# A change to a kernel

A Trainium2 kernel in raw Bass. Each change is traced through the code before it is run; then its result is given, and at the end why.

## The inputs

The reference program's inputs, by name, type and shape:

~~~text
L0_attn_hidden_states: float32 [4, 256, 256]
L0_attn_position_ids: int32 [4, 256]
L0_attn_q_w: float32 [256, 256]
L0_attn_k_w: float32 [256, 256]
L0_attn_v_w: float32 [256, 256]
L0_attn_o_w: float32 [256, 256]
L0_attn_W1: float32 [32, 8, 8]
L0_attn_b1: float32 [32, 1, 8]
L0_attn_ttt_norm_weight: float32 [32, 8]
L0_attn_ttt_norm_bias: float32 [32, 8]
L0_attn_ttt_lr_weight: float32 [32, 1, 256]
L0_attn_ttt_lr_bias: float32 [32, 1]
L0_attn_learnable_token_idx: float32 [16]
L0_attn_post_norm_weight: float32 [256]
L0_attn_post_norm_bias: float32 [256]
L0_ffn_router_gate: float32 [8, 256]
L0_ffn_expert_gate_up: float32 [8, 256, 256]
L0_ffn_expert_down: float32 [8, 128, 256]
~~~

## The kernel

This version passes the check below. Parts that the changes do not touch are left out, as marked.

~~~python
import concourse.bass as bass
from concourse import mybir
from contextlib import ExitStack
F32 = mybir.dt.float32
U32 = mybir.dt.uint32
ALU = mybir.AluOpType
ACT = mybir.ActivationFunctionType
AX = mybir.AxisListType
P = 128
B, L, HS = 4, 256, 256
NH, HD, K = 32, 8, 16
NG = 8
GT = L // NG
KC = HS // P
HH = P // HD
C1 = HD + 1
NE, NI = 8, 128
NF = 2 * B
NS = NF * NE // 2
FIRST_HALF = [0, 2, 2, 3, 3, 3, 3, 3]
SLOTS = [0, 4, 4, 4, 4, 4, 4, 4]
SMALL_WIDTHS = dict(ident=P, gam_row=HS, w0=C1 * HD, gam=HD, bet=HD, lrb=1, lti=K, inv=K, bet_row=HS, iota=NE, bmask=4,
                    cmask=4, mask_tok=GT, mask_last=GT, post_w=KC, post_b=KC, sel=P)
SMALL, SMALL_N = {}, 0
for name, width in SMALL_WIDTHS.items():
    SMALL[name] = (SMALL_N, width)
    SMALL_N += width
EARLY_N = SMALL["bet_row"][0]
EPS, EPS_IN = 1e-6, 1e-5
F32R = mybir.dt.float32r
TOP = 0xFFFFF000
BR = P + 1
RT = NH + NE
def build(nc, x_bt_d, small_d, wkv_d, wq_d, wlrt_d, gup_d, down_d, wo_d, out_d):
    wblk_d = nc.dram_tensor("w_blocks", [B * KC * BR, P], F32, kind="Internal")
    with ExitStack() as ctx:
        def sb(name, shape, dt=F32):
            return ctx.enter_context(nc.sbuf_tensor(name, shape, dt))
        def sem(name):
            return ctx.enter_context(nc.semaphore(name))
        bank = [ctx.enter_context(nc.psum_tensor(f"bank{i}", [P, 512], F32)) for i in range(8)]
# ... lines 42 to 51 left out
        def part(name):
            a, n = SMALL[name]
            return small[:, a:a + n]
# ... lines 55 to 77 left out
        mask = sb("mask", [P, GT])
# ... lines 79 to 83 left out
        KP = sb("KP", [P, 2, C1, GT])
        KT = sb("KT", [P, 2, GT, C1])
        QP = sb("QP", [P, 2, GT, HD])
# ... lines 87 to 92 left out
        T = sb("T", [P, 5, HD * K])
        S = sb("S", [P, 3, K])
# ... lines 95 to 99 left out
        W = bank[3][:, P:P + HD * C1]
# ... lines 101 to 104 left out
        sgpad = sb("sgpad", [P, 2, NH, B, HD])
        dW = sb("dW", [P, C1 * HD])
        A = sb("A", [P, 2, 4, KC * B * GT])
        wblk = sb("wblk", [P, 2, B * KC, P])
        mx = sb("mx", [P, NF, 8])
        mi = sb("mi", [P, NF, 8], U32)
        mif = sb("mif", [P, NF, 2])
        gap = sb("gap", [P, NF])
        s12 = sb("s12", [P, 2, NF])
        oh = sb("oh", [P, 2, NF, NE])
        wexp = sb("wexp", [P, NF, NE])
        gate = sb("gate", [P, 2, 2, NI])
        upw = sb("upw", [P, 2, 2, NI])
        hh = sb("hh", [P, 2, 2, NI])
        hT = sb("hT", [P, 2, 2, P])
        G = sb("G", [P, NF, HS])
# ... lines 121 to 138 left out
        def flat(a):
            return a.rearrange("p a b c -> p (a b c)") if len(a.shape) == 4 else a.rearrange("p a b -> p (a b)")
# ... lines 141 to 151 left out
        S_ = {n: sem("s_" + n) for n in names.split()}
        ROWS = slice(0, P)
        block = ctx.enter_context(nc.Block())
        def f_bank(f):
            return 2 + f % 4
        @block.sync
        def _(sp):
# ... lines 159 to 170 left out
            def save_w(j):
                sp.wait_ge(S_["wrow"], j + 1)
                if j:
                    sp.wait_ge(S_["w_loaded"], 16 * j)
                sp.dma_start(bass.AP(wblk_d, 0, [[HD * P + HD, P], [P, HD], [1, HD]]),
                             wrow[:, 0:HD * HD].rearrange("p (c d) -> p c d", d=HD)).then_inc(S_["w_saved"], 16)
            def load_w(j):
                sp.wait_ge(S_["w_saved"], 16 * (j + 1))
                if j >= 2:
                    sp.wait_ge(S_["z0"], j - 1)
                sp.dma_start(wblk[:, j % 2, :, :],
                             bass.AP(wblk_d, 0, [[P, P], [BR * P, B * KC], [1, P]])).then_inc(S_["w_loaded"], 16)
            def save_b(j):
                if j:
                    sp.wait_ge(S_["b_saved"], 64 * j)
                else:
                    sp.wait_ge(S_["xnT"], 5)
                for b in range(B):
                    sp.dma_start(biasr[j % 4:j % 4 + 1, j // 4, :].rearrange("p (h b d) -> p b h d", b=B, d=HD)[:, b],
                                 wrow[b * NH:b * NH + NH, HD * HD:]).then_inc(S_["b_saved"], 16)
# ... lines 191 to 203 left out
            for f in range(0, NF, 2):
                sp.wait_ge(S_["fin"], f + 2)
                sp.dma_start(out_d[:, f:f + 2, :], G[:, f:f + 2, :]).then_inc(S_["out"], 16)
            sp.wait_ge(S_["out"], 16 * NF // 2)
        @block.gpsimd
        def _(pool):
            mask_bc = mask[:, :].unsqueeze(1).broadcast_to([P, KC * B, GT])
            def mask_scores(j, i):
                pool.wait_ge(S_["scored"], 4 * j + i)
                scores = A[:, j % 2, i - 1, :].rearrange("p (h t) -> p h t", t=GT)
                pool.tensor_tensor(scores, scores, mask_bc, ALU.mult).then_inc(S_["masked"], 1)
# ... lines 215 to 219 left out
            def link(ins):
                n[0] += 1
                ins.then_inc(S_["pool0"], 1)
                pool.wait_ge(S_["pool0"], n[0])
            def centre(full, tree, m):
                v = full.rearrange("p (m d) -> p m d", d=HD)
                t4 = tree.rearrange("p (m d) -> p m d", d=4)
                link(pool.tensor_tensor(t4, v[:, :, 0:4], v[:, :, 4:8], ALU.add))
                link(pool.tensor_tensor(t4[:, :, 0:2], t4[:, :, 0:2], t4[:, :, 2:4], ALU.add))
                link(pool.tensor_tensor(t4[:, :, 0:1], t4[:, :, 0:1], t4[:, :, 1:2], ALU.add))
                link(pool.tensor_scalar(t4[:, :, 0:1], t4[:, :, 0:1], -1.0 / HD, 0.0, ALU.mult, ALU.add))
                return pool.tensor_tensor(v, v, t4[:, :, 0:1].broadcast_to([P, m, HD]), ALU.add)
# ... lines 232 to 234 left out
            def normalise_input(first, end, count):
                pool.wait_ge(S_["rin"], count)
                for j in range(first, end):
                    pool.tensor_scalar(xn[:, j, :], x_bt[:, j, :], mv[:, j, 0:1], rstd_in[:, j:j + 1],
                                       ALU.subtract, ALU.mult).then_inc(S_["xn"], 1)
            def bias_targets(j):
                pool.wait_ge(S_["pair_done"] if j else S_["pair0T"], j or 1)
                q = QP[:, j % 2, :, :]
                pool.tensor_tensor(q, q, gb[:, :].unsqueeze(1).broadcast_to([P, GT, HD]), ALU.add).then_inc(S_["targets"], 1)
            def masked_queries(j):
                pool.wait_ge(S_["qchc"], 2 + 2 * (j // 4))
                if j >= 2:
                    pool.wait_ge(S_["sc"], 4 * (j - 1))
                for h in range(4):
                    pool.tensor_scalar(xqm[:, j % 2, :, :, h, :], xqT[:, :, :, GT * j:GT * j + GT],
                                       cmask[:, h:h + 1], 0.0, ALU.mult, ALU.add).then_inc(S_["queries"], 1)
            def hidden_product(i):
                pool.wait_ge(S_["gact"], 3 * (i + 1))
                if i >= 2:
                    pool.wait_ge(S_["hTp"], i - 1)
                pool.tensor_tensor(hh[:, i % 2, :, :], gate[:, i % 2, :, :], upw[:, i % 2, :, :],
                                   ALU.mult).then_inc(S_["h"], 1)
            def half_scale(u):
                for k in range(2):
                    pool.wait_ge(S_["zc"], 4 * u + 4)
                    if u:
                        pool.wait_ge(S_["yn"], 2 * (k + 1))
                    pool.tensor_tensor(zg[:, k, :].rearrange("p (b c) -> p b c", c=HS),
                                       zc[:, u, 512 * k:512 * k + 512].rearrange("p (b c) -> p b c", c=HS),
                                       gam_row.unsqueeze(1).broadcast_to([P, 2, HS]), ALU.mult).then_inc(S_["zg"], 1)
            def pad_grads(j):
                pool.wait_ge(S_["sgT"], j + 1)
                if j >= 2:
                    pool.wait_ge(S_["z"], 2 * (j - 1))
                for hf in range(KC):
                    heads = slice(HH * hf, HH * hf + HH)
                    pool.tensor_tensor(sgpad[:, j % 2, heads, :, :],
                                       sgT[:, :].rearrange("p (h d) -> p h d", d=HD)[:, heads].unsqueeze(2)
                                       .broadcast_to([P, HH, B, HD]),
                                       bmask.unsqueeze(1).unsqueeze(3).broadcast_to([P, HH, B, HD]),
                                       ALU.mult).then_inc(S_["sgp"], 1)
            def residual(f):
                pool.wait_ge(S_["res"], f + 1)
                pool.tensor_tensor(G[:, f, :], G[:, f, :], x_tok[:, f, :], ALU.add).then_inc(S_["fin"], 1)
            def lower_half(n):
                full, hi, lo = splits[n]
                pool.wait_ge(S_["hi"], n + 1)
                for c in range(0, 2048, 512):
                    pool.tensor_tensor(lo[:, c:c + 512].bitcast(F32R), full[:, c:c + 512], hi[:, c:c + 512],
                                       ALU.subtract).then_inc(S_["split"], 1)
            bias_targets(0)
            normalise_input(1, 4, 2)
            normalise_input(4, 8, 3)
            pool.wait_ge(S_["small2"], 16)
            bias_targets(1)
            lower_half(0)
            masked_queries(0)
            lower_half(1)
            pool.wait_ge(S_["mask"], 1)
            mask_scores(0, 1)
            lower_half(2)
            masked_queries(1)
            for i in range(2, 5):
                mask_scores(0, i)
            def query_bias(n):
                pool.wait_ge(S_["rowsc"], 4)
                for i in range(n, n + 2):
                    rows = xqb[:, i // B, i % B, :]
                    pool.tensor_tensor(rows, rows, bet_row, ALU.add).then_inc(S_["xqb"], 1)
            slot = 0
            for j in range(1, NG):
                if j == 6:
                    half_scale(0)
                if j > 1:
                    mask_scores(j, 1)
                    hidden_product(slot)
                    mask_scores(j, 2)
                    pad_grads(j - 1)
                    mask_scores(j, 3)
                    hidden_product(slot + 1)
                else:
                    mask_scores(1, 1)
                    pad_grads(0)
                    mask_scores(1, 2)
                    mask_scores(1, 3)
                    hidden_product(slot)
                mask_scores(j, 4)
                if j + 1 < NG:
                    masked_queries(j + 1)
                    bias_targets(j + 1)
                for i in range(slot + 1 if j == 1 else slot + 2, slot + SLOTS[j]):
                    hidden_product(i)
                if j < 5:
                    query_bias(2 * (j - 1))
                slot += SLOTS[j]
            pad_grads(NG - 1)
            for i in range(slot, NS):
                hidden_product(i)
                if i == slot:
                    half_scale(1)
            pool.wait_ge(S_["xt"], 16)
            for f in range(NF):
                residual(f)
        @block.scalar
        def _(act):
            act.dma_start(x_bt[P // 2:P, 0, :], x_bt_d[P // 2:P, 0, :]).then_inc(S_["x_0"], 16)
# ... lines 341 to 343 left out
            def input_std(n, first, end):
                act.wait_ge(S_["var"], n + 1)
                if n == 0:
                    act.wait_ge(S_["dve0"], 3)
                act.activation(std_in[:, first:end], mv[:, first:end, 1], ACT.Sqrt,
                               bias=eps_in[:, 0:1]).then_inc(S_["std"], 1)
            def xn_out0():
                act.wait_ge(S_["xnT"], 1)
                act.copy(xnT[:, :, 0, :], bank[4][:, 0:KC * P].rearrange("p (k t) -> p k t", k=KC)).then_inc(S_["xnTc"], 1)
            def xn_out(banks, count, first, end):
                for k in range(KC):
                    act.wait_ge(S_["xnT"], count + k)
                    act.copy(xnT[:, k, first:end, :].rearrange("p j t -> p (j t)"),
                             bank[banks[k]][:, 0:P * (end - first)]).then_inc(S_["xnTc"], 1)
            def keys_out(n, banks, first, end):
                for hf in range(KC):
                    act.wait_ge(S_["kch"], 2 * n + hf + 1)
                    act.copy(xkT[:, hf, first:end, :].rearrange("p j t -> p (j t)"),
                             bank[banks[hf]][:, P * (first % 4):P * (first % 4) + P * (end - first)]).then_inc(S_["kchc"], 1)
            def queries_out(u):
                for hf in range(KC):
                    act.wait_ge(S_["qch"], 2 * u + hf + 1)
                    act.copy(xqT[:, hf, :, P * u:P * u + P].rearrange("p b (j t) -> p j b t", t=GT),
                             bank[hf][:, :].rearrange("p (j b t) -> p j b t", j=4, b=B)).then_inc(S_["qchc"], 1)
            def rates(n, first, end):
                act.wait_ge(S_["etaT"], n + 1)
                if n == 0:
                    act.wait_ge(S_["small"], 16)
                act.activation(sig[:, GT * first:GT * end], eta[:, GT * first:GT * end], ACT.Sigmoid,
                               bias=lrb).then_inc(S_["sig"], 1)
            def query_rows(u):
                for i in range(2 * u, 2 * u + 2):
                    act.wait_ge(S_["rows"], i + 1)
                    act.copy(xqb[:, u, :, P * (i % 2):P * (i % 2) + P],
                             bank[4 + 2 * (i % 2)][:, :].rearrange("p (b c) -> p b c", b=B)).then_inc(S_["rowsc"], 1)
            def high_half(n):
                act.wait_ge(S_["top"], n + 1)
                act.copy(splits[n][1].bitcast(F32R), tops[n]).then_inc(S_["hi"], 1)
            def scores_out(j, i):
                act.wait_ge(S_["sc"], 4 * j + i)
                act.activation(A[:, j % 2, i - 1, :], bank[2][:, 0:256], ACT.Identity,
                               bias=one[:, 0:1]).then_inc(S_["scored"], 1)
            def step_std(n):
                act.wait_ge(S_["vrc"], n + 1)
                act.activation(sv[:, 0, :], sxx[:, :], ACT.Sqrt, bias=eps[:, 0:1], scale=1.0 / HD).then_inc(S_["rstd"], 1)
            def expert_slot(i):
                f, e = divmod(i, 4)
                if i < NS:
                    bk = bank[4 + i % 2][:, :].rearrange("p (e g i) -> p e g i", e=2, g=2)
                    act.wait_ge(S_["gu"], i + 1)
                    if i >= 2:
                        act.wait_ge(S_["h"], i - 1)
                    act.activation(gate[:, i % 2, :, :], bk[:, :, 0, :], ACT.Silu).then_inc(S_["gact"], 1)
                    for r in range(2):
                        act.activation(upw[:, i % 2, r, :], bk[:, r, 1, :], ACT.Copy,
                                       scale=wexp[:, f, 2 * e + r:2 * e + r + 1]).then_inc(S_["gact"], 1)
                if 1 <= i <= NS:
                    act.wait_ge(S_["hTp"], i)
                    if i >= 3:
                        act.wait_ge(S_["y"], i - 2)
                    act.copy(hT[:, (i - 1) % 2, :, :].rearrange("p e t -> p (e t)"), bank[6][:, 0:2 * P]).then_inc(S_["hT"], 1)
                if i >= 5 and e == 1:
                    act.wait_ge(S_["y"], i - 1)
                    act.activation(G[:, f - 1, :], bank[7][:, 0:HS], ACT.Silu).then_inc(S_["g"], 1)
            def preload_sqrt(n):
                act.activation(warm[:, n:n + 1], eps[:, :], ACT.Sqrt)
            def half_out(u):
                if u:
                    act.wait_ge(S_["zv"], 2)
                views = (zsq.rearrange("p w (k h d) -> p (w k) h d", k=2, d=HD),
                         x_bt[:, 4 * u:4 * u + 4, :].rearrange("p b (h d) -> p b h d", d=HD))
                for view, func in zip(views, (ACT.Square, ACT.Copy)):
                    for k in range(2):
                        if func == ACT.Square:
                            act.wait_ge(S_["z"], 8 * u + 6 + k + 1)
                        act.activation(view[:, :, HH * k:HH * k + HH, :].rearrange("p b h d -> p h b d"),
                                       bank[k][:, :].rearrange("p (h b d) -> p h b d", b=B, d=HD), func
                                       ).then_inc(S_["zc"], 1)
            def norm_z(u):
                for k in range(2):
                    act.wait_ge(S_["zv"], 2 * u + k + 1)
                    act.activation(zs[:, k, :], zv[:, k, :], ACT.Sqrt, bias=eps[:, 0:1], scale=1.0 / HD).then_inc(S_["zs"], 1)
            def norm_o(u):
                for k in range(2):
                    act.wait_ge(S_["ov"], 2 * u + k + 1)
                    act.activation(osd[:, 2 * k:2 * k + 2], omv[:, 2 * k:2 * k + 2, 1], ACT.Sqrt,
                                   bias=eps[:, 0:1]).then_inc(S_["os"], 1)
            def post_rows(f):
                act.wait_ge(S_["yTp"], f + 1)
                for k in range(KC):
                    act.activation(yT[:, f // B, k, :, f % B, :],
                                   bank[f_bank(f)][:, P * k:P * k + P].rearrange("p (j t) -> p j t", t=GT), ACT.Identity,
                                   scale=post_w[:, k:k + 1], bias=post_b[:, k:k + 1]).then_inc(S_["yT"], 1)
# ... lines 437 to 444 left out
            keys_out(0, (0, 1), 0, 4)
            step_std(1)
            xn_out((2, 4), 4, 4, 8)
            high_half(0)
            queries_out(0)
            rates(1, 1, NG)
            high_half(1)
            keys_out(1, (0, 1), 4, 8)
            act.wait_ge(S_["gap"], 1)
            act.activation(s12[:, 0, :], gap[:, :], ACT.Sigmoid).then_inc(S_["s12"], 1)
            act.activation(s12[:, 1, :], gap[:, :], ACT.Sigmoid, scale=-1.0).then_inc(S_["s12"], 1)
            preload_sqrt(1)
            act.wait_ge(S_["hi"], 2)
            scores_out(0, 1)
            step_std(2)
            high_half(2)
            scores_out(0, 2)
            scores_out(0, 3)
            query_rows(0)
            scores_out(0, 4)
            queries_out(1)
            query_rows(1)
            scores_out(1, 1)
            slot = 0
            for j in range(1, NG):
                if j > 1:
                    step_std(2 * j)
                if j == 5:
                    half_out(0)
                scores_out(j, 2)
                scores_out(j, 3)
                if j == 1:
                    act.wait_ge(S_["wx"], 1)
                    expert_slot(0)
                else:
                    expert_slot(slot + 1)
                scores_out(j, 4)
                for i in range(slot + 1 if j == 1 else slot + 2, slot + FIRST_HALF[j]):
                    expert_slot(i)
                preload_sqrt(2 * j)
                step_std(2 * j + 1)
                for i in range(slot + FIRST_HALF[j], slot + SLOTS[j]):
                    expert_slot(i)
                slot += SLOTS[j]
                if j + 1 < NG:
                    scores_out(j + 1, 1)
                    expert_slot(slot)
                    preload_sqrt(2 * j + 1)
            act.wait_ge(S_["small2"], 16)
            norm_z(0)
            expert_slot(slot)
            half_out(1)
            norm_o(0)
            norm_z(1)
            for i in range(slot + 1, NS):
                expert_slot(i)
            post_rows(0)
            expert_slot(NS)
            post_rows(1)
            norm_o(1)
            post_rows(2)
            post_rows(3)
            expert_slot(NS + 1)
            for f in range(4, NF):
                post_rows(f)
        @block.vector
        def _(v):
            n0 = [0]
            def link(ins, semaphore=S_["dve0"], count=n0):
                count[0] += 1
                ins.then_inc(semaphore, 1)
                v.wait_ge(semaphore, count[0])
# ... lines 517 to 519 left out
            def input_stats(sem_name, first, end):
                v.wait_ge(S_[sem_name], 16 if first else 32)
                for j in range(first, end):
                    ins = v.bn_stats(stats[:, j, :], x_bt[:, j, :])
                link(ins)
                for j in range(first, end):
                    ins = v.bn_aggr(mv[:, j, :], stats[:, j, :])
                ins.then_inc(S_["var"], 1)
            def input_rstd(n, first, end):
                v.wait_ge(S_["std"], n + 1)
                v.reciprocal(rstd_in[:, first:end], std_in[:, first:end]).then_inc(S_["rin"], 1)
# ... lines 531 to 533 left out
            v.tensor_scalar(xn[:, 0, :], x_bt[:, 0, :], mv[:, 0, 0:1], rstd_in[:, 0:1],
                            ALU.subtract, ALU.mult).then_inc(S_["xn0"], 1)
            v.wait_ge(S_["small"], 16)
            v.tensor_tensor(g2[:, :], gam, gam, ALU.mult)
# ... lines 538 to 550 left out
            def token_rates():
                link(v.tensor_tensor(tok[:, :], inv, lti, ALU.add))
                link(v.tensor_scalar(tok[:, :], tok[:, :], 0.0, None, ALU.max))
                link(v.tensor_scalar(ntok[:, :], tok[:, K - 1:K], -1.0 / HD, None, ALU.mult))
            def score_masks():
                v.wait_ge(S_["small2"], 16)
                v.tensor_scalar(mask2[:, :], mask_last, tok[:, K - 1:K], None, ALU.mult)
                link(v.tensor_tensor(mask[:, :].rearrange("p (m t) -> p m t", t=K),
                                     mask_tok.rearrange("p (m t) -> p m t", t=K),
                                     tok[:, :].unsqueeze(1).broadcast_to([P, 2, K]), ALU.mult))
                v.tensor_tensor(mask[:, :], mask[:, :], mask2[:, :], ALU.add).then_inc(S_["mask"], 1)
            rows_out = bank[7][:, 0:NG * RT].rearrange("p (j e) -> p j e", e=RT)
            def rates_to_pairs(n, first, end):
                v.wait_ge(S_["eta"], n + 1)
                v.transpose(eta[:, GT * first:GT * end].rearrange("p (j t) -> p j t", t=GT),
                            rows_out[:, first:end, 0:NH]).then_inc(S_["etaT"], 1)
            def keys_by_token(ring, rows):
                return v.transpose(KT[:, ring, :, 0:HD].rearrange("p t c -> p c t"), rows.rearrange("p (h c) -> p c h", c=HD))
            def keys_by_channel(ring, rows):
                return v.transpose(KP[:, ring, 0:HD, :], rows.rearrange("p (h c) -> p c h", c=HD))
            def targets_by_token(ring, rows):
                return v.transpose(QP[:, ring, :, :].rearrange("p t c -> p c t"), rows.rearrange("p (h c) -> p c h", c=HD))
            def group_to_pairs(ring, bk):
                keys_by_channel(ring, bk[:, 0:256])
                keys_by_token(ring, bk[:, 0:256])
                return targets_by_token(ring, bk[:, 256:512])
            r0 = [0]
            def route_gap():
                v.wait_ge(S_["eta"], 2)
                logits = rows_out[:, :, NH:RT]
                for f in range(NF):
                    ins = v.max(mx[:, f, :], logits[:, f, :])
                link(ins, S_["rdve"], r0)
                v.tensor_tensor(gap[:, :], mx[:, :, 0], mx[:, :, 1], ALU.subtract).then_inc(S_["gap"], 1)
                for f in range(NF):
                    ins = v.max_index(mi[:, f, :], mx[:, f, :], logits[:, f, :])
                link(ins, S_["rdve"], r0)
                link(v.tensor_copy(mif[:, :, :], mi[:, :, 0:2]), S_["rdve"], r0)
            def route_weights():
                for k in range(2):
                    link(v.tensor_tensor(oh[:, k, :, :], iota.unsqueeze(1).broadcast_to([P, NF, NE]),
                                         mif[:, :, k:k + 1].broadcast_to([P, NF, NE]), ALU.is_equal), S_["rdve"], r0)
                v.wait_ge(S_["s12"], 2)
                for k in range(2):
                    link(v.tensor_tensor(oh[:, k, :, :], oh[:, k, :, :],
                                         s12[:, k, :].unsqueeze(2).broadcast_to([P, NF, NE]), ALU.mult), S_["rdve"], r0)
                v.tensor_tensor(wexp[:, :, :], oh[:, 0, :, :], oh[:, 1, :, :], ALU.add).then_inc(S_["wx"], 1)
            OPS = 18
            def minibatch(j, ring, m, fill, last=False):
                n = j * 2 + m
                kt = KT[:, ring, K * m:K * m + K, :]
# ... lines 602 to 605 left out
                chain = S_["chain"]
                done = lambda k: v.wait_ge(chain, n * OPS + k)
                td = lambda a: a.rearrange("p (t d) -> p t d", d=HD)
                b3 = lambda a: a.unsqueeze(2).broadcast_to([P, K, HD])
# ... lines 610 to 681 left out
                v.scalar_tensor_tensor(out=W, in0=dW[:, :], scalar=ntok[:, 0:1], in1=W,
                                       op0=ALU.mult, op1=ALU.add).then_inc(S_["w"], 1)
            def upper_half(n):
                if n < 2:
                    v.wait_ge(S_[f"gup{n}"], 16)
                else:
                    v.wait_ge(S_["xnTc"], 5)
                if n == 2:
                    v.wait_ge(S_["hi"], 1)
                elif n == 0:
                    v.wait_ge(S_["xn"], 7)
                full = splits[n][0]
                v.tensor_scalar(tops[n].bitcast(U32), full.bitcast(U32), TOP, None, ALU.bitwise_and).then_inc(S_["top"], 1)
            def group(j, ring, late=None, last=False):
                def next_pairs(i):
                    if i == 0 and not last:
                        v.wait_ge(S_["pair"], j + 1)
                        first = isinstance(j, int) and j == 1
                        group_to_pairs(1 - ring, bank[5 if first else 2]).then_inc(S_["pair_done"], 1)
                    if late and i == 1:
                        late()
                minibatch(j, ring, 0, next_pairs)
                minibatch(j, ring, 1, lambda i: None, last)
                gradients_out(j)
            def gradients_out(j):
                if not isinstance(j, int) or j:
                    v.wait_ge(S_["sgp"], 2 * j)
                v.transpose(sgT[:, :].rearrange("p (h d) -> p d h", d=HD),
                            sgb[:, :, :].rearrange("p d t -> p (d t)")).then_inc(S_["sgT"], 1)
            def half_variance(u):
                for k in range(2):
                    v.wait_ge(S_["zc"], 4 * u + 2)
                    v.tensor_reduce(zv[:, k, :], zsq[:, k, :].rearrange("p (a d) -> p a d", d=HD), AX.X,
                                    ALU.add).then_inc(S_["zv"], 1)
# ... lines 716 to 733 left out
            def half_normalise(u):
                p0 = post_count
                for k in range(2):
                    v.wait_ge(S_["os"], 2 * u + k + 1)
                    link(v.reciprocal(ors[:, 2 * k:2 * k + 2], osd[:, 2 * k:2 * k + 2]), S_["post0"], p0)
                    for b in range(2):
                        i = 2 * k + b
                        v.tensor_scalar(yn[:, u, i, :], o[:, k, HS * b:HS * b + HS], omv[:, i, 0:1], ors[:, i:i + 1],
                                        ALU.subtract, ALU.mult).then_inc(S_["yn"], 1)
            def gate_rows():
                for f in range(NF):
                    v.wait_ge(S_["o"], f + 1)
                    v.wait_ge(S_["g"], f + 1)
                    v.tensor_tensor(G[:, f, :], bank[f_bank(f)][:, 256:512], G[:, f, :], ALU.mult).then_inc(S_["res"], 1)
# ... lines 748 to 761 left out
            def second_fills(i):
                if i == 0:
                    v.wait_ge(S_["pair"], 1)
                    group_to_pairs(1, bank[6]).then_inc(S_["pair_done"], 1)
                elif i == 1:
                    score_masks()
                    upper_half(0)
                else:
                    upper_half(1)
                    rates_to_pairs(1, 1, NG)
# ... lines 772 to 775 left out
            v.wait_ge(S_["keys0"], 1)
            minibatch(0, 0, 0, first_fills)
            minibatch(0, 0, 1, second_fills)
            gradients_out(0)
            route_gap()
            v.wait_ge(S_["sig"], 2)
            def routes_and_inputs():
                route_weights()
                upper_half(2)
            group(1, 1, routes_and_inputs)
            with v.Fori(0, 4, 2) as i:
                group(i + 2, 0)
                group(i + 3, 1)
            group(6, 0)
            group(7, 1, last=True)
            half_variance(0)
            half_out_rows(0)
# ... lines 793 to 798 left out
        def _(pe):
# ... lines 800 to 803 left out
            def xn_channels(banks, first, end):
                for k in range(KC):
                    for j in range(first, end):
                        pe.wait_ge(S_["xn"], j)
                        ins = pe.transpose(bank[banks[k]][:, P * (j - first):P * (j - first) + P], xn[:, j, P * k:P * k + P], ident)
                    ins.then_inc(S_["xnT"], 1)
            def channels(w, banks, u, name, first=0, end=4):
                for hf in range(KC):
                    for k in range(KC):
                        ins = pe.matmul(bank[banks[hf]][:, P * first:P * end], w[:, k, P * hf:P * hf + P],
                                        xnT[:, k, 4 * u + first:4 * u + end, :].rearrange("p j t -> p (j t)"),
                                        start=(k == 0), stop=(k == KC - 1))
                    ins.then_inc(S_[name], 1)
            def rates(first, end):
                for j in range(first, end):
                    for k in range(KC):
                        ins = pe.matmul(bank[7][:, RT * j:RT * j + RT], xnT[:, k, j, :], wlrt[:, k, :],
                                        start=(k == 0), stop=(k == KC - 1))
                ins.then_inc(S_["eta"], 1)
            def pair_rows(j, bk):
                for hf in range(KC):
                    pe.transpose(bk[:, P * hf:P * hf + P], xkT[:, hf, j, :], ident)
                return target_rows(j, bk[:, 256:512])
            def target_rows(j, rows):
                for k in range(KC):
                    ins = pe.matmul(rows, xnT[:, k, j, :], wt[:, k, :], start=(k == 0), stop=(k == KC - 1))
                return ins
            def key_rows(j, rows):
                for k in range(KC):
                    ins = pe.matmul(rows, xnT[:, k, j, :], wk[:, k, :], start=(k == 0), stop=(k == KC - 1))
                return ins
            def tile(j, i):
                bk = bank[2]
                if i == 1 and 1 < j < NG - 1:
                    pe.wait_ge(S_["pair_done"], j + 1)
                elif i == 1 and j == 0:
                    pe.wait_ge(S_["xnTc"], 5)
                else:
                    pe.wait_ge(S_["scored"], 4 * j + max(i - 1, 0))
                if i == 0:
                    pair_rows(j + 1, bk).then_inc(S_["pair"], 1)
                else:
                    q = i - 1
                    pe.wait_ge(S_["queries"], 4 * (j + 1))
                    for hf in range(KC):
                        for b in range(B):
                            ins = pe.matmul(bk[32 * b:32 * b + 32, P * hf:P * hf + P],
                                            xkT[32 * q:32 * q + 32, hf, j, GT * b:GT * b + GT],
                                            xqm[32 * q:32 * q + 32, j % 2, hf, b, :, :].rearrange("p h t -> p (h t)"),
                                            start=True, stop=True)
                    ins.then_inc(S_["sc"], 1)
            def query_rows(u):
                pe.wait_ge(S_["qchc"], 2 * (u + 1))
                if u:
                    pe.wait_ge(S_["rowsc"], 2)
                else:
                    pe.wait_ge(S_["xnTc"], 5)
                    pe.wait_ge(S_["pair_done"], 1)
                for hf in range(KC):
                    for b in range(B):
                        ins = pe.transpose(bank[4 + 2 * hf][:, P * b:P * b + P], xqT[:, hf, b, P * u:P * u + P], ident)
                    ins.then_inc(S_["rows"], 1)
            def expert_slot(i):
                if i < NS:
                    f, e = divmod(i, 4)
                    if i >= 2:
                        pe.wait_ge(S_["gact"], 3 * (i - 1))
                    else:
                        pe.wait_ge(S_["rowsc"], 4)
                        pe.wait_ge(S_["pair_done"], 2)
                        pe.wait_ge(S_["split"], 12)
                        pe.wait_ge(S_["hi"], 3)
                    terms = [(x, w, k) for k in range(KC) for x, w in ((xn_hi, gup_hi), (xn_hi, gup_lo), (xn_lo, gup_hi))]
                    for n, (x, w, k) in enumerate(terms):
                        ins = pe.matmul(bank[4 + i % 2][:, :], x[:, k, f, :].bitcast(F32R),
                                        w[:, k, 2 * e:2 * e + 2, :].rearrange("p e i -> p (e i)").bitcast(F32R),
                                        start=(n == 0), stop=(n == len(terms) - 1))
                    ins.then_inc(S_["gu"], 1)
                if 1 <= i <= NS:
                    pe.wait_ge(S_["h"], i)
                    if i >= 2:
                        pe.wait_ge(S_["hT"], i - 1)
                    for r in range(2):
                        ins = pe.transpose(bank[6][:, P * r:P * r + P], hh[:, (i - 1) % 2, r, :], ident)
                    ins.then_inc(S_["hTp"], 1)
                if i >= 2:
                    f, e = divmod(i - 2, 4)
                    pe.wait_ge(S_["hT"], i - 1)
                    if i == 2:
                        pe.wait_ge(S_["wx"], 1)
                        pe.wait_ge(S_["down"], 16)
                    if e == 0 and f:
                        pe.wait_ge(S_["g"], f)
                    for r in range(2):
                        ins = pe.matmul(bank[7][:, 0:HS], hT[:, i % 2, r, :], down[:, 2 * e + r, :],
                                        start=(e == 0 and r == 0), stop=(e == 3 and r == 1))
                    ins.then_inc(S_["y"], 1)
            def group_start(j):
                pe.wait_ge(S_["w_loaded"], 16 * (j + 1))
                if j == 0:
                    pe.wait_ge(S_["qchc"], 4)
                if j == 4:
                    pe.wait_ge(S_["zc"], 4)
                rows_j = slice(32 * (j % 4), 32 * (j % 4) + 32)
                for hf in range(KC):
                    for b in range(B):
                        ins = pe.matmul(bank[hf][rows_j, :].rearrange("p (h b d) -> p h b d", b=B, d=HD)[:, :, b, :],
                                        xqT[:, hf, b, GT * j:GT * j + GT], wblk[:, j % 2, KC * b + hf, :],
                                        start=(b == 0), stop=False, skip_group_check=True)
                ins.then_inc(S_["z0"], 1)
            def group_end(j):
                pe.wait_ge(S_["masked"], 4 * (j + 1))
                rows_j = slice(32 * (j % 4), 32 * (j % 4) + 32)
                for h in range(NH):
                    hf, r = divmod(h, HH)
                    q, c = r // 4, GT * (4 * hf + r % 4)
                    if r == 0:
                        pe.wait_ge(S_["sgp"], 2 * j + hf + 1)
                    ins = pe.matmul(bank[hf][rows_j, 4 * HD * r:4 * HD * r + 4 * HD], A[:, j % 2, q, c:c + GT],
                                    sgpad[:, j % 2, h, :, :].rearrange("p b d -> p (b d)"),
                                    start=False, stop=(j % 4 == 3 and r == HH - 1), skip_group_check=True)
                    if r == HH - 1:
                        ins.then_inc(S_["z"], 1)
            def half_bias(u):
                pe.wait_ge(S_["small2"], 16)
                pe.wait_ge(S_["b_saved"], 256 * (u + 1))
                for k in range(2):
                    pe.matmul(bank[k][:, :], sel, biasr[:, u, 512 * k:512 * k + 512],
                              start=False, stop=False, skip_group_check=True)
            def post_channels(f):
                pe.wait_ge(S_["yn"], f + 1)
                if f >= 4:
                    pe.wait_ge(S_["res"], f - 3)
                for k in range(KC):
                    ins = pe.transpose(bank[f_bank(f)][:, P * k:P * k + P], yn[:, f // 4, f % 4, P * k:P * k + P], ident)
                ins.then_inc(S_["yTp"], 1)
            def project(f):
                pe.wait_ge(S_["yT"], 8 * (f // B + 1))
                for k in range(KC):
                    ins = pe.matmul(bank[f_bank(f)][:, 256:512], yT[:, f // B, k, f % B].rearrange("p b t -> p (b t)"), wo[:, k, :],
                                    start=(k == 0), stop=(k == KC - 1))
                ins.then_inc(S_["o"], 1)
# ... lines 946 to 966 left out
            channels(wq, (0, 1), 0, "qch")
            pe.wait_ge(S_["xnTc"], 5)
            pe.wait_ge(S_["etaT"], 1)
            rates(1, NG)
            pe.wait_ge(S_["qchc"], 2)
            channels(wk, (0, 1), 1, "kch")
            tile(0, 1)
            tile(0, 2)
            tile(0, 3)
            query_rows(0)
            tile(0, 4)
            pe.wait_ge(S_["kchc"], 4)
            channels(wq, (0, 1), 1, "qch")
            query_rows(1)
            slot = 0
            for j in range(1, NG):
                last = slot + SLOTS[j]
                tile(j, 1)
                if j == 1:
                    group_start(0)
                    tile(j, 2)
                    tile(j, 3)
                    expert_slot(slot)
                    tile(j, 4)
                    expert_slot(slot + 1)
                    tile(j + 1, 0)
                else:
                    expert_slot(slot)
                    tile(j, 2)
                    if j != 5:
                        group_start(j - 1)
                    tile(j, 3)
                    expert_slot(slot + 1)
                    tile(j, 4)
                for i in range(slot + 2, last):
                    expert_slot(i)
                    if i == slot + 2 and 1 < j < NG - 2:
                        tile(j + 1, 0)
                if j == 5:
                    group_start(4)
                if j == 4:
                    half_bias(0)
                group_end(j - 1)
                slot = last
            group_start(NG - 1)
            half_bias(1)
            pe.wait_ge(S_["wo"], 16)
            for i in range(slot, NS):
                expert_slot(i)
                if i == slot:
                    group_end(NG - 1)
            pe.wait_ge(S_["gact"], 3 * NS)
            for f in range(4):
                post_channels(f)
            expert_slot(NS)
            expert_slot(NS + 1)
            for f in range(4):
                project(f)
            for f in range(4, NF):
                post_channels(f)
            for f in range(4, NF):
                project(f)
def kernel(**inputs):
# ... lines 1030 to 1033 left out
    def in_major(w):
        return w.T.reshape(KC, P, -1).transpose(1, 0, 2)
    def rep(w):
        return np.broadcast_to(w.reshape(1, -1), (P, w.size))
    def pairs(w):
        return np.broadcast_to(w.reshape(1, NH, -1), (B, NH, w.size // NH)).reshape(P, -1)
# ... lines 1040 to 1066 left out
    aps = [nc.dram_tensor(k, w.shape, F32, kind="ExternalInput").ap() for k, w in arrays.items()]
    out = nc.dram_tensor("out", (P, NF, HS), F32, kind="ExternalOutput").ap()
# ... lines 1069 to 1072 left out
~~~

## The check

Each version is built for the chip and then run in the instruction-level simulator with its race detector on. The run must end, and the outputs must be finite and agree with the reference within bounds. A version can fail by a data race, a semaphore race, a deadlock, NaN or inf, wrong values, a read of memory that it has not written, or a refusal by the build. The simulator fills memory that was never written with NaN and refuses most reads of bytes that still belong to an earlier tile. The race detector takes semaphore waits and drains, with what follows from them, as order. Queue order serves between TensorE's matmuls and transposes, except in the row-tile case below; on another engine it does not order a compute instruction's write after an earlier compute instruction's read, whatever the distance. It also counts as data races, when nothing orders them, two engines on one PSUM bank and 32-partition quadrant, reads included; two matmuls from different row tiles of one tiling mode into one bank and quadrant; and two Pool instructions in which different Q7 cores both read or both write the same 16 partitions, the cores being counted from each operand's start partition. A wait on an engine's compute instruction covers its earlier compute instructions. Most reads of SBUF or PSUM bytes last written under another tensor's name are refused, padding included.

## Change 1, to the kernel above

~~~diff
--- before.py
+++ after.py
@@ -17,8 +17,7 @@
 NE, NI = 8, 128
 NF = 2 * B
 NS = NF * NE // 2
-FIRST_HALF = [0, 2, 2, 3, 3, 3, 3, 3]
-SLOTS = [0, 4, 4, 4, 4, 4, 4, 4]
+SLOTS = [0, 3, 5, 5, 5, 5, 5, 4]
 SMALL_WIDTHS = dict(ident=P, gam_row=HS, w0=C1 * HD, gam=HD, bet=HD, lrb=1, lti=K, inv=K, bet_row=HS, iota=NE, bmask=4,
                     cmask=4, mask_tok=GT, mask_last=GT, post_w=KC, post_b=KC, sel=P)
 SMALL, SMALL_N = {}, 0
@@ -108,7 +107,7 @@
         wblk = sb("wblk", [P, 2, B * KC, P])
         mx = sb("mx", [P, NF, 8])
         mi = sb("mi", [P, NF, 8], U32)
-        mif = sb("mif", [P, NF, 2])
+        mif = bank[3][:, 488:488 + 2 * NF].rearrange("p (f k) -> p f k", k=2)
         gap = sb("gap", [P, NF])
         s12 = sb("s12", [P, 2, NF])
         oh = sb("oh", [P, 2, NF, NE])
@@ -279,9 +278,7 @@
             def lower_half(n):
                 full, hi, lo = splits[n]
                 pool.wait_ge(S_["hi"], n + 1)
-                for c in range(0, 2048, 512):
-                    pool.tensor_tensor(lo[:, c:c + 512].bitcast(F32R), full[:, c:c + 512], hi[:, c:c + 512],
-                                       ALU.subtract).then_inc(S_["split"], 1)
+                pool.tensor_tensor(lo.bitcast(F32R), full, hi, ALU.subtract).then_inc(S_["split"], 1)
             bias_targets(0)
             normalise_input(1, 4, 2)
             normalise_input(4, 8, 3)
@@ -290,11 +287,10 @@
             lower_half(0)
             masked_queries(0)
             lower_half(1)
-            pool.wait_ge(S_["mask"], 1)
-            mask_scores(0, 1)
             lower_half(2)
             masked_queries(1)
-            for i in range(2, 5):
+            pool.wait_ge(S_["mask"], 1)
+            for i in range(1, 5):
                 mask_scores(0, i)
             def query_bias(n):
                 pool.wait_ge(S_["rowsc"], 4)
@@ -303,30 +299,33 @@
                     pool.tensor_tensor(rows, rows, bet_row, ALU.add).then_inc(S_["xqb"], 1)
             slot = 0
             for j in range(1, NG):
-                if j == 6:
-                    half_scale(0)
+                slots = list(range(slot, slot + SLOTS[j]))
+                slot += SLOTS[j]
+                if j == 1:
+                    hidden_product(slots.pop(0))
+                    pad_grads(0)
+                else:
+                    pad_grads(j - 1)
+                    hidden_product(slots.pop(0))
+                mask_scores(j, 1)
                 if j > 1:
-                    mask_scores(j, 1)
-                    hidden_product(slot)
                     mask_scores(j, 2)
-                    pad_grads(j - 1)
-                    mask_scores(j, 3)
-                    hidden_product(slot + 1)
+                    hidden_product(slots.pop(0))
                 else:
-                    mask_scores(1, 1)
-                    pad_grads(0)
-                    mask_scores(1, 2)
-                    mask_scores(1, 3)
-                    hidden_product(slot)
+                    hidden_product(slots.pop(0))
+                    mask_scores(j, 2)
+                mask_scores(j, 3)
+                hidden_product(slots.pop(0))
                 mask_scores(j, 4)
                 if j + 1 < NG:
                     masked_queries(j + 1)
                     bias_targets(j + 1)
-                for i in range(slot + 1 if j == 1 else slot + 2, slot + SLOTS[j]):
+                if 1 < j < 6:
+                    query_bias(2 * (j - 2))
+                if j == 5:
+                    half_scale(0)
+                for i in slots:
                     hidden_product(i)
-                if j < 5:
-                    query_bias(2 * (j - 1))
-                slot += SLOTS[j]
             pad_grads(NG - 1)
             for i in range(slot, NS):
                 hidden_product(i)
@@ -454,57 +453,52 @@
             act.activation(s12[:, 0, :], gap[:, :], ACT.Sigmoid).then_inc(S_["s12"], 1)
             act.activation(s12[:, 1, :], gap[:, :], ACT.Sigmoid, scale=-1.0).then_inc(S_["s12"], 1)
             preload_sqrt(1)
+            high_half(2)
+            queries_out(1)
+            step_std(2)
+            query_rows(0)
+            query_rows(1)
             act.wait_ge(S_["hi"], 2)
-            scores_out(0, 1)
-            step_std(2)
-            high_half(2)
-            scores_out(0, 2)
-            scores_out(0, 3)
-            query_rows(0)
-            scores_out(0, 4)
-            queries_out(1)
-            query_rows(1)
-            scores_out(1, 1)
+            for i in range(1, 5):
+                scores_out(0, i)
+            act.wait_ge(S_["wx"], 1)
             slot = 0
             for j in range(1, NG):
+                slots = list(range(slot, slot + SLOTS[j]))
+                slot += SLOTS[j]
+                expert_slot(slots.pop(0))
+                if j == 1:
+                    preload_sqrt(3)
+                    scores_out(1, 1)
+                    step_std(3)
+                    expert_slot(slots.pop(0))
+                    scores_out(1, 2)
+                else:
+                    preload_sqrt(2 * j)
+                    scores_out(j, 1)
+                    step_std(2 * j)
+                    scores_out(j, 2)
+                    if j == 4:
+                        half_out(0)
+                    expert_slot(slots.pop(0))
+                scores_out(j, 3)
+                expert_slot(slots.pop(0))
+                scores_out(j, 4)
                 if j > 1:
-                    step_std(2 * j)
-                if j == 5:
-                    half_out(0)
-                scores_out(j, 2)
-                scores_out(j, 3)
-                if j == 1:
-                    act.wait_ge(S_["wx"], 1)
-                    expert_slot(0)
-                else:
-                    expert_slot(slot + 1)
-                scores_out(j, 4)
-                for i in range(slot + 1 if j == 1 else slot + 2, slot + FIRST_HALF[j]):
+                    preload_sqrt(2 * j + 1)
+                    step_std(2 * j + 1)
+                for i in slots:
                     expert_slot(i)
-                preload_sqrt(2 * j)
-                step_std(2 * j + 1)
-                for i in range(slot + FIRST_HALF[j], slot + SLOTS[j]):
-                    expert_slot(i)
-                slot += SLOTS[j]
-                if j + 1 < NG:
-                    scores_out(j + 1, 1)
-                    expert_slot(slot)
-                    preload_sqrt(2 * j + 1)
             act.wait_ge(S_["small2"], 16)
+            expert_slot(NS)
+            expert_slot(NS + 1)
             norm_z(0)
-            expert_slot(slot)
             half_out(1)
             norm_o(0)
             norm_z(1)
-            for i in range(slot + 1, NS):
-                expert_slot(i)
-            post_rows(0)
-            expert_slot(NS)
-            post_rows(1)
+            for f in range(4):
+                post_rows(f)
             norm_o(1)
-            post_rows(2)
-            post_rows(3)
-            expert_slot(NS + 1)
             for f in range(4, NF):
                 post_rows(f)
         @block.vector
@@ -585,7 +579,7 @@
                 for f in range(NF):
                     ins = v.max_index(mi[:, f, :], mx[:, f, :], logits[:, f, :])
                 link(ins, S_["rdve"], r0)
-                link(v.tensor_copy(mif[:, :, :], mi[:, :, 0:2]), S_["rdve"], r0)
+                link(v.tensor_copy(mif, mi[:, :, 0:2]), S_["rdve"], r0)
             def route_weights():
                 for k in range(2):
                     link(v.tensor_tensor(oh[:, k, :, :], iota.unsqueeze(1).broadcast_to([P, NF, NE]),
@@ -692,12 +686,14 @@
                     v.wait_ge(S_["xn"], 7)
                 full = splits[n][0]
                 v.tensor_scalar(tops[n].bitcast(U32), full.bitcast(U32), TOP, None, ALU.bitwise_and).then_inc(S_["top"], 1)
-            def group(j, ring, late=None, last=False):
+            def group(j, ring, early=None, late=None, last=False):
                 def next_pairs(i):
                     if i == 0 and not last:
                         v.wait_ge(S_["pair"], j + 1)
                         first = isinstance(j, int) and j == 1
                         group_to_pairs(1 - ring, bank[5 if first else 2]).then_inc(S_["pair_done"], 1)
+                    if early and i == 0:
+                        early()
                     if late and i == 1:
                         late()
                 minibatch(j, ring, 0, next_pairs)
@@ -779,10 +775,7 @@
             gradients_out(0)
             route_gap()
             v.wait_ge(S_["sig"], 2)
-            def routes_and_inputs():
-                route_weights()
-                upper_half(2)
-            group(1, 1, routes_and_inputs)
+            group(1, 1, lambda: upper_half(2), route_weights)
             with v.Fori(0, 4, 2) as i:
                 group(i + 2, 0)
                 group(i + 3, 1)
@@ -871,7 +864,7 @@
                     else:
                         pe.wait_ge(S_["rowsc"], 4)
                         pe.wait_ge(S_["pair_done"], 2)
-                        pe.wait_ge(S_["split"], 12)
+                        pe.wait_ge(S_["split"], 3)
                         pe.wait_ge(S_["hi"], 3)
                     terms = [(x, w, k) for k in range(KC) for x, w in ((xn_hi, gup_hi), (xn_hi, gup_lo), (xn_lo, gup_hi))]
                     for n, (x, w, k) in enumerate(terms):
@@ -970,56 +963,44 @@
             rates(1, NG)
             pe.wait_ge(S_["qchc"], 2)
             channels(wk, (0, 1), 1, "kch")
-            tile(0, 1)
-            tile(0, 2)
-            tile(0, 3)
-            query_rows(0)
-            tile(0, 4)
             pe.wait_ge(S_["kchc"], 4)
             channels(wq, (0, 1), 1, "qch")
+            query_rows(0)
             query_rows(1)
+            tile(0, 1)
+            group_start(0)
+            for i in range(2, 5):
+                tile(0, i)
             slot = 0
             for j in range(1, NG):
-                last = slot + SLOTS[j]
+                slots = list(range(slot, slot + SLOTS[j]))
+                slot += SLOTS[j]
+                expert_slot(slots.pop(0))
                 tile(j, 1)
                 if j == 1:
-                    group_start(0)
-                    tile(j, 2)
-                    tile(j, 3)
-                    expert_slot(slot)
-                    tile(j, 4)
-                    expert_slot(slot + 1)
-                    tile(j + 1, 0)
-                else:
-                    expert_slot(slot)
-                    tile(j, 2)
-                    if j != 5:
-                        group_start(j - 1)
-                    tile(j, 3)
-                    expert_slot(slot + 1)
-                    tile(j, 4)
-                for i in range(slot + 2, last):
-                    expert_slot(i)
-                    if i == slot + 2 and 1 < j < NG - 2:
-                        tile(j + 1, 0)
-                if j == 5:
-                    group_start(4)
+                    expert_slot(slots.pop(0))
                 if j == 4:
                     half_bias(0)
                 group_end(j - 1)
-                slot = last
-            group_start(NG - 1)
+                tile(j, 2)
+                if j > 1:
+                    expert_slot(slots.pop(0))
+                tile(j, 3)
+                expert_slot(slots.pop(0))
+                tile(j, 4)
+                group_start(j)
+                if j + 2 < NG:
+                    tile(j + 1, 0)
+                for i in slots:
+                    expert_slot(i)
             half_bias(1)
+            expert_slot(NS)
+            expert_slot(NS + 1)
+            group_end(NG - 1)
             pe.wait_ge(S_["wo"], 16)
-            for i in range(slot, NS):
-                expert_slot(i)
-                if i == slot:
-                    group_end(NG - 1)
             pe.wait_ge(S_["gact"], 3 * NS)
             for f in range(4):
                 post_channels(f)
-            expert_slot(NS)
-            expert_slot(NS + 1)
             for f in range(4):
                 project(f)
             for f in range(4, NF):
~~~

### Trace

1. Hunks in diff order.
- Constants: `FIRST_HALF` is deleted. `SLOTS` becomes `[0, 3, 5, 5, 5, 5, 5, 4]`.
- `mif` moves from its own SBUF tensor to `bank[3][:, 488:504]`.
- `lower_half`: four 512-wide subtractions become one, so `split` gains 1 per call.
- Pool prologue: all `mask_scores(0, i)` move after `lower_half(2)` and `masked_queries(1)`.
- Pool loop: new slot list, `pad_grads` earlier, `query_bias` at j = 2..5, `half_scale(0)` at j = 5.
- Scalar: `high_half(2)`, `queries_out(1)` and `query_rows` come before the scores; new loop, `half_out(0)` at j = 4, new tail.
- Vector: `mif` operand form; `group` gains `early`, so `upper_half(2)` runs at fill 0 and `route_weights` at fill 1.
- PE: `split` wait 12 becomes 3; prologue reordered; `group_start(j)` at the end of trip j, `group_end(j - 1)` after `tile(j, 1)`; tail rewritten.

2. `mif` in PSUM. The view is F32, 16 columns, ending at 504 of 512. VectorE writes it with `tensor_copy(mif, mi[:, :, 0:2])`, a 4-byte dtype, before `route_weights` reads it. The `is_equal` has `iota` in SBUF (`SMALL`) and one PSUM input, which is legal. `W` covers bank 3 columns 128..199, so the bytes do not overlap it. Could another engine touch bank 3 during these accesses? The printed PE users are `post_channels` and `project` through `f_bank`, which wait for `yn`, long after `wx`. Whether `sxx` or another minibatch tensor read by ScalarE sits in bank 3 is left out. This stays a possibility only.

3. `split`. `lower_half` is called for n = 0, 1, 2, giving 3, and PE waits `S_["split"], 3`. The sliced forms covered all 2048 columns, as the whole operands do. The counts agree.

4. Prologue cycle check. ScalarE waits `top` 3 in `high_half(2)` before `step_std(2)`. `top` 3 comes from `upper_half(2)` at fill 0 of minibatch (1,0), which needs `pair` 2, `xnTc` 5 and `hi` 1. No printed `tile` call yields pair 2, since the first, `tile(2, 0)`, builds rows for group 3; so it comes from the omitted PE prologue. Fill 0 must precede the vector wait for `rstd` 3; that position is in the omitted minibatch lines. Next, `queries_out(1)` needs `qch` 4; PE issues those channels after `kchc` 4, which `keys_out(1, ...)` supplied earlier on ScalarE. No printed cycle.

5. PE `group_start(0)` sits between `tile(0, 1)` and `tile(0, 2)`. It waits `w_loaded` 16 and `qchc` 4. `queries_out(1)` is ahead of `scores_out(0, 1)` on ScalarE, so it does not wait for PE to go further. It closes.

6. Trip j = 1. Slots are 0, 1, 2. PE: slot 0, tile(1,1), slot 1, `group_end(0)`, tile(1,2), tile(1,3), slot 2, tile(1,4), `group_start(1)`, tile(2,0). ScalarE: slot 0, scores 1, `step_std(3)`, slot 1, scores 2, 3, slot 2, scores 4. Pool: h0, `pad_grads(0)`, mask 1, h1, mask 2, 3, h2, mask 4. PE slot 1 needs `h` 1, from gact 3 out of ScalarE slot 0. `group_end(0)` needs masked 4 and `sgp` 1 and 2, supplied before mask(1,1). PE slot 2 needs `h` 2, from gact 6 after mask(1,1). All are reached.

7. Trip j = 2. Slots 3..7: three popped, 6 and 7 at the end. `tile(2, 1)` waits `pair_done` 3; the vector group 2 gets `pair` 3 from the `tile(2, 0)` already issued. `group_end(1)` waits masked 8 and `sgp` 3, 4; Pool starts the trip with `pad_grads(1)`. `gradients_out(2)` wants `sgp` 4, also from that call. No cycle.
Is `A[:, j % 2]` free for `scores_out(j, 1)`? Its reader `group_end(j - 2)` is issued in PE trip j-1, ahead of `tile(j, 1)`, whose `sc` ScalarE waits for. This is ordered.

8. Trip j = 4. PE runs `half_bias(0)`, then `group_end(3)`, making `z` 8, then tile(4,2). ScalarE does scores 2, then `half_out(0)`, which waits `z` 7 and 8 and makes `zc` 4. `group_start(4)` waits `zc` 4 after tile(4,4). Banks 0 and 1 are read before their first quadrant is rewritten. Pool's `half_scale(0)` at j = 5 waits `zc` 4: supplied.

9. Last trip and tails. The slot sum is 3 + 5·5 + 4 = 32, and `NS = NF * NE // 2` = 8·8/2 = 32. After the loop `slot` is 32 on every engine, where the old total was 28.
PE tail: `half_bias(1)`, `expert_slot(32)`, `expert_slot(33)`, `group_end(7)`. `h` 32 comes from Pool's last slot 31 in trip 7. `sgp` 16 comes from `pad_grads(7)`. ScalarE runs slots 32 and 33, then `half_out(1)` on `z` 15 and 16. These meet.

10. Pool tail. The diff leaves it alone: `for i in range(slot, NS): hidden_product(i)`, and inside that loop `if i == slot: half_scale(1)`. With slot = 32 the range is `range(32, 32)`, which is empty. Is `half_scale(1)` called anywhere else? The new loop calls only `half_scale(0)`, at j == 5. Before the change the range was 28..31 and the call happened at i = 28. So the second half's call has vanished.

11. Consequence. Each `half_scale(u)` increments `zg` twice. Now `zg` ends at 2 instead of 4, and `zg[:, k, :]` is never refilled from `zc[:, 1, ...]`. The consumer, `half_out_rows`, is left out. The producer's second-half wait `S_["yn"], 2 * (k + 1)` shows that the same buffer is reused once VectorE has consumed it, so the consumer needs a later `zg` count for half 1, which no instruction supplies. VectorE would stop there: `yn` stays at 4. PE `post_channels(4)` waits `S_["yn"], 5`, so `yTp` stays at 4. `project(4)` waits `yT` 16, `gate_rows` waits `o` 5, Pool's `residual(4)` waits `res` 5, and sync waits `fin` 6. Everything ends blocked. If the omitted consumer lacked such a wait, stale half 0 rows would be used instead, giving wrong values; a producer that increments `zg` makes this unlikely.

12. Weighing. The bank 3 placement and the fill position depend on omitted lines and remain possible only. The missing `half_scale(1)` is certain on every schedule, fixed by 32 = NS and the empty range. The forecast is that the first half completes and the second never gets its `zg` increments, so the run stops with engines waiting.

Verdict before the run: it deadlocks (chance of passing: 4 in 100).

### Result

The version deadlocked.

~~~text
DeadlockException: Deadlock detected!
simulate(): machine quiescent with 24 timeline(s) still parked — deadlock:
  core 0 I-152: parked on SemWait { wait: SyncWait { sync_type: semaphore, id: 187, ant_name: Some("s_fin"), wait_mode: sem_ge_imm, wait_value: Some(2), wait_reg: None }, receive_overhead_ns: 0 }
  core 0 I-1972: parked on SemWait { wait: SyncWait { sync_type: semaphore, id: 176, ant_name: Some("s_zg"), wait_mode: sem_ge_imm, wait_value: Some(3), wait_reg: None }, receive_overhead_ns: 7 }
  core 0 I-3345: parked on SemWait { wait: SyncWait { sync_type: semaphore, id: 182, ant_name: Some("s_yn"), wait_mode: sem_ge_imm, wait_value: Some(5), wait_reg: None }, receive_overhead_ns: 12 }
  core 0 I-464: parked on SemWait { wait: SyncWait { sync_type: semaphore, id: 186, ant_name: Some("s_res"), wait_mode: sem_ge_imm, wait_value: Some(1), wait_reg: None }, receive_overhead_ns: 35 }
[cut]
~~~

## Trying a fix

Step 10 found it: `half_scale(1)` sits in an empty loop, so `s_zg` stops at 2 and I-1972 waits for 3. The waits on `s_yn` 5, `s_res` 1 and `s_fin` 2 likely follow. The repair calls `half_scale(1)` unconditionally after `pad_grads(NG - 1)`.

~~~diff
--- before.py
+++ after.py
@@ -328,8 +328,5 @@
                     hidden_product(i)
             pad_grads(NG - 1)
-            for i in range(slot, NS):
-                hidden_product(i)
-                if i == slot:
-                    half_scale(1)
+            half_scale(1)
             pool.wait_ge(S_["xt"], 16)
             for f in range(NF):
~~~

The call raises `zg` to 4. Its waits can be met: `zc` 8 follows `z` 16, for which Pool has already supplied `masked` 32 and `sgp` 16, and `yn` 4 comes from the first half. No printed wait in that chain needs a later Pool instruction. The risk is a second fault in the tail, such as a race on banks 2 to 5, which the stop kept from running; the printed waits on `yn`, `yT` and `res` appear to cover it. Chance of passing: 85 in 100.

The patched version passed the check.

The run confirms that the two `zg` increments were what the program lacked; the version was not run on a chip. The patch cures the fault and adds no order beyond what the call already carries. It gives up no part of the change: the loop that it removes was empty, and Pool's slot work stays in the main loop. The tail fault that the forecast feared did not appear. No other printed place needs the same repair.

## Why change 1 failed

The deciding rule comes from the code: a semaphore wait can end only if the program issues enough increments, and a call nested in an empty loop issues none. In the starting kernel `SLOTS` left four slots for the tail, and that remainder alone kept the call alive. A chip would hang too, since the Trainium skill on debugging hangs names unsatisfiable semaphore waits as a cause; this was not run on one.

The trace in hindsight. The forecast was right. Step 10 decided it: `range(32, 32)` is empty and no other `half_scale(1)` exists.

Step 11 is false in its tail: "`gate_rows` waits `o` 5, Pool's `residual(4)` waits `res` 5, and sync waits `fin` 6". The message shows waits for `s_res` 1 and `s_fin` 2, so `gate_rows` had not finished its first row when the run stopped; the call order on VectorE is left out, but a stop at `zg` ahead of `gate_rows` fits. PE also stops in `post_channels(4)`, so `project(4)` is not reached.

Step 12 is false in "the first half completes": no row of `G` was finished.

Step 1 is false in "all `mask_scores(0, i)` move": only `mask_scores(0, 1)` and its `mask` wait move, since the calls for i = 2, 3 and 4 already stood after `lower_half(2)` and `masked_queries(1)`. Nothing in the forecast rests on this.

Step 11 inferred the consumer's wait from left-out `half_out_rows`; the message shows a wait for `s_zg` 3, though not the line that it stands in. The patched version settles the doubts over `mif` in bank 3 and the fill position in steps 2 and 4 for the checker.

To carry over. When a change moves work items out of a tail loop into the main loop, recompute the tail's range, and look for unrelated calls nested in its body whose semaphore increments vanish when the range is empty.
